# A change to a kernel

A Trainium2 kernel in raw Bass. Each change is traced through the code before it is run; then its result is given, and at the end why.

## The inputs

From the reference program:

~~~python
kernel_name = 'mk_metaformer_d1_conv_nhwc512_r4_fe1062'
_drawn_inputs = setup_inputs
def setup_inputs(seed: int=0):
    np.random.seed(seed)
    _w = jnp.asarray
    def _rec_inputs():
        import jax
        import jax.numpy as jnp
        _gk = jax.random.key(seed)
        x = -0.000125 + 0.9999 * jax.random.normal(jax.random.fold_in(_gk, 1), (16, 16, 16, 128), jnp.float32)
        return x
    x = _rec_inputs()
    def _L0_conv_setup():
        import jax, jax.numpy as jnp
        import numpy as np
        B, H, W, C = (16, 16, 16, 128)
        DIM, VDIM = (64, 64)
        key = jax.random.key(seed)
        ks = jax.random.split(key, 5)
        s = 0.02
        return {'x': jax.random.normal(ks[0], (B, H, W, C), jnp.float32), 'Wq': jax.random.normal(ks[1], (C, DIM), jnp.float32) * s, 'bq': jnp.zeros((DIM,), jnp.float32), 'Wk': jax.random.normal(ks[2], (C, VDIM), jnp.float32) * s, 'bk': jnp.zeros((VDIM,), jnp.float32), 'Wv': jax.random.normal(ks[3], (C, VDIM), jnp.float32) * s, 'bv': jnp.zeros((VDIM,), jnp.float32), 'Wr': jax.random.normal(ks[4], (DIM, C), jnp.float32) * s, 'br': jnp.zeros((C,), jnp.float32)}
    _L0_conv_all = _L0_conv_setup()
    _L0_conv_in = {k: v for k, v in _L0_conv_all.items() if k in ('Wq', 'bq', 'Wk', 'bk', 'Wv', 'bv', 'Wr', 'br')}
    del _L0_conv_all
    def _L0_ffn_setup():
        import jax, jax.numpy as jnp
        import numpy as np
        NUM_EXPERTS = 8
        TOP_K = 2
        key = jax.random.key(seed)
        ks = jax.random.split(key, 6)
        B, S, D, F, E = (2, 512, 128, 384, NUM_EXPERTS)
        scale = 0.02
        return {'x': jax.random.normal(ks[0], (B, S, D), dtype=jnp.float32), 'Wg': jax.random.normal(ks[1], (D, E), dtype=jnp.float32) * scale, 'W1': jax.random.normal(ks[2], (E, D, F), dtype=jnp.float32) * scale, 'W2': jax.random.normal(ks[3], (E, F, D), dtype=jnp.float32) * scale, 'W3': jax.random.normal(ks[4], (E, D, F), dtype=jnp.float32) * scale, 'b3': jax.random.normal(ks[5], (E, F), dtype=jnp.float32) * scale}
    _L0_ffn_all = _L0_ffn_setup()
    _L0_ffn_in = {k: v for k, v in _L0_ffn_all.items() if k in ('Wg', 'W1', 'W2', 'W3', 'b3')}
    del _L0_ffn_all
    return {'x': x, 'L0_conv_Wq': _L0_conv_in['Wq'], 'L0_conv_bq': _L0_conv_in['bq'], 'L0_conv_Wk': _L0_conv_in['Wk'], 'L0_conv_bk': _L0_conv_in['bk'], 'L0_conv_Wv': _L0_conv_in['Wv'], 'L0_conv_bv': _L0_conv_in['bv'], 'L0_conv_Wr': _L0_conv_in['Wr'], 'L0_conv_br': _L0_conv_in['br'], 'L0_ffn_Wg': _L0_ffn_in['Wg'], 'L0_ffn_W1': _L0_ffn_in['W1'], 'L0_ffn_W2': _L0_ffn_in['W2'], 'L0_ffn_W3': _L0_ffn_in['W3'], 'L0_ffn_b3': _L0_ffn_in['b3']}
def setup_inputs(seed=0):
    import zlib
    import numpy as np
    out = dict(_drawn_inputs(seed))
    spreads = {'L0_conv_bq': (0.0, 0.8),
     'L0_conv_bk': (0.0, 0.8),
     'L0_conv_bv': (0.0, 0.8),
     'L0_conv_br': (0.0, 0.1)}
    factors = {'L0_conv_Wq': 8.0,
     'L0_conv_Wk': 8.0,
     'L0_conv_Wv': 8.0,
     'L0_conv_Wr': 8.0,
     'L0_ffn_Wg': 8.0,
     'L0_ffn_W1': 7.884,
     'L0_ffn_W2': 7.832,
     'L0_ffn_W3': 7.863,
     'L0_ffn_b3': 8.0}
    for name, (base, spread) in spreads.items():
        noise = np.random.default_rng([zlib.crc32(name.encode()), seed]).standard_normal(out[name].shape)
        drawn = base * np.exp(spread * noise) if base else spread * noise
        out[name] = jnp.asarray(drawn.astype(out[name].dtype))
    for name, factor in factors.items():
        out[name] = (out[name] * factor).astype(out[name].dtype)
    return out
~~~

## The kernel

This version passes the check below. Parts that the changes do not touch are left out, as marked.

~~~python
from contextlib import ExitStack
import concourse.bass as bass
from concourse import mybir
F32 = mybir.dt.float32
BF16 = mybir.dt.bfloat16
I32 = mybir.dt.int32
U32 = mybir.dt.uint32
ALU = mybir.AluOpType
ACT = mybir.ActivationFunctionType
AX = mybir.AxisListType
P = 128
LN_C_EPS = 1e-6
LN_T_EPS = 1e-5
def ds(start, size):
    return slice(start, start + size) if isinstance(start, int) else bass.ds(start, size)
class Step:
    def __init__(self, pair, offset):
        self.pair, self.offset = pair, offset
        self.par = offset % 2
        self.half = pair + offset // 2
        self.n = pair * 2 + offset
    def shift(self, k):
        return Step(self.pair, self.offset + k)
class Slot:
    def __init__(self, rnd, offset, ring, tiles):
# ... lines 26 to 29 left out
        self.round = rnd + offset // ring
    def shift(self, k):
        return Slot(self.rnd, self.offset + k, self.size, self.tiles)
    def has(self, k):
        return not isinstance(self.n, int) or 0 <= self.n + k < self.tiles
def build(nc, x, Wq, bq, Wk, bk, Wv, bv, Wr, br, Wg, W1, W2, W3, b3, out):
    B, H, W, C = x.shape
    TOK = B * H * W
    NT = TOK // P
    DIM = Wq.shape[1]
    VDIM = Wk.shape[1]
    E, _, F = W1.shape
    TPU = 4
    NU = NT // TPU
    IMG = H * W
    K = 2
    KF = F // P
    REGION = TOK + P
    NS = (K * TOK + E * (P - 1)) // P
    SPARE = NS - K * TOK // P
    ROW = P + 2
    RING = 6
    DEST, WEIGHT = P, P + 1
    assert IMG == 2 * P and C == P and 2 * DIM == P and 2 * VDIM == P and NU % 2 == 0
    x_tok = x.rearrange("b h w c -> (b h w) c").rearrange("(b p s) c -> p b (s c)", p=P, s=2)
    out_tok = out.rearrange("b h w c -> (b h w) c").rearrange("(b p s) c -> p b (s c)", p=P, s=2)
    sorted_rows = nc.dram_tensor("sorted_rows", [E * REGION + SPARE * P, ROW], F32)
    result_rows = nc.dram_tensor("result_rows", [K * TOK + (E + SPARE) * P, P], F32)
    with ExitStack() as ctx:
        def sb(name, shape, dt=F32):
            return ctx.enter_context(nc.sbuf_tensor(name, shape, dt))
        def sem(name):
            return ctx.enter_context(nc.semaphore(name))
        bank = [ctx.enter_context(nc.psum_tensor(f"bank{i}", [P, 512], F32)) for i in range(8)]
# ... lines 64 to 71 left out
        dest_ids = sb("dest_ids", [P, NT, K], I32)
        iota_s = sb("iota_s", [1, NS])
        iota_si = sb("iota_si", [1, NS], I32)
        eps_c = sb("eps_c", [P, 1])
        eps_t = sb("eps_t", [P, 1])
        pad_rows = sb("pad_rows", [P, E + SPARE, ROW])
        wvk = sb("wvk", [P, P])
        bvk = sb("bvk", [P, 1])
# ... lines 80 to 90 left out
        b3_all = sb("b3_all", [P, E, F])
        x_all = sb("x_all", [P, NT, C])
        x1_all = sb("x1_all", [P, NT, C])
        stats_c = sb("stats_c", [P, TPU, 6])
        mv_c = sb("mv_c", [P, TPU, 2])
        stats_t = sb("stats_t", [P, TPU, 6])
        mv_t = sb("mv_t", [P, TPU, 2])
        log_c = sb("log_c", [P, TPU])
        log_t = sb("log_t", [P, TPU])
        r0_c = sb("r0_c", [P, TPU])
        r0_t = sb("r0_t", [P, TPU])
        nt_c = [sb(f"newton_c{i}", [P, TPU]) for i in range(3)]
        nt_t = [sb(f"newton_t{i}", [P, TPU]) for i in range(3)]
        rstd_c = sb("rstd_c", [P, TPU])
        rstd_t = sb("rstd_t", [P, TPU])
        shift_c = sb("shift_c", [P, TPU])
        shift_t = sb("shift_t", [P, TPU])
        xn = [sb(f"xn{i}", [P, TPU, C]) for i in range(2)]
        xn_t = sb("xn_t", [P, TPU * P])
        col_max = sb("col_max", [P, 2])
# ... lines 111 to 163 left out
        wqr_ps = sem("wqr_ps")
        wqr_sb = sem("wqr_sb")
        x_in = [sem(f"x_in{i}") for i in range(2)]
        lnc_stats = sem("lnc_stats")
        lnc_r0 = sem("lnc_r0")
        lnc_rstd = sem("lnc_rstd")
        xn_ready = sem("xn_ready")
        xnt_ps = sem("xnt_ps")
        xnt_sb = sem("xnt_sb")
# ... lines 173 to 181 left out
        mix_sb = sem("mix_sb")
        attn_ps = sem("attn_ps")
        x1_ready = sem("x1_ready")
        lnt_stats = sem("lnt_stats")
        lnt_r0 = sem("lnt_r0")
        lnt_rstd = sem("lnt_rstd")
        tn_ready = sem("tn_ready")
        tnt_ps = sem("tnt_ps")
        tnt_sb = sem("tnt_sb")
# ... lines 191 to 196 left out
        scattered = [sem(f"scattered{i}") for i in range(2)]
        bn_c_steps = sem("bn_c_steps")
        bn_t_steps = sem("bn_t_steps")
        newton_c_steps = sem("newton_c_steps")
        newton_t_steps = sem("newton_t_steps")
        max_steps = sem("max_steps")
        sum_steps = sem("sum_steps")
        pick_steps = sem("pick_steps")
        weight_steps = sem("weight_steps")
        place_steps = sem("place_steps")
        table_steps = sem("table_steps")
        log_c_steps = sem("log_c_steps")
        log_t_steps = sem("log_t_steps")
        pool_steps = sem("pool_steps")
        waited_dve = sem("waited_dve")
        waited_pool = sem("waited_pool")
        counts_ps = sem("counts_ps")
# ... lines 214 to 231 left out
        res_ready = sem("res_ready")
        out_done = [sem(f"out_done{i}") for i in range(2)]
        POOL_CONSTS = 7
        SCATTERS = K * TPU
        block = ctx.enter_context(nc.Block())
        def at_least(eng, semaphore, value):
            if not (isinstance(value, int) and value <= 0):
                eng.wait_ge(semaphore, value)
        def wait_in_front(eng, own, *waits):
            for semaphore, value in waits:
                eng.wait_ge(semaphore, value)
            eng.sem_inc(own, 1)
        def run_slots(eng, step, before=None):
# ... lines 245 to 255 left out
        def _(sp):
            def load_x(u):
                at_least(sp, x_in[u.par], u.half * 16)
                sp.dma_start(x_all[:, ds(u.n * TPU, TPU), :].rearrange("p (b s) c -> p b (s c)", s=2),
                             x_tok[:, ds(u.n * 2, 2), :]).then_inc(x_in[u.par], 16)
            load_x(Step(0, 0))
            load_x(Step(0, 1))
            with sp.Fori(1, NU // 2) as q:
                load_x(Step(q, 0))
                load_x(Step(q, 1))
            sp.dma_start(w1[:], W1.rearrange("e c f -> c e f")).then_inc(expert_in, 16)
            sp.dma_start(w3[:], W3.rearrange("e c f -> c e f")).then_inc(expert_in, 16)
            sp.dma_start(w2[:], W2.rearrange("e (k p) d -> p e k d", p=P)).then_inc(expert_in, 16)
            sp.dma_start(b3_all[:].rearrange("p e f -> p (e f)"),
                         b3.rearrange("e f -> (e f)").partition_broadcast(P)).then_inc(expert_in, 16)
            sp.wait_ge(pool_consts, POOL_CONSTS)
            for i in range(SPARE):
                first = E * REGION + i * P
                sp.dma_start(sorted_rows[first:first + P, :], pad_rows[:, E + i, :]).then_inc(pads_in, 16)
            sp.wait_ge(count_ready, 1)
            for e in range(E):
                n_rows = sp.value_load(count_i[0:1, e:e + 1], min_val=0, max_val=TOK)
                sp.dma_start(sorted_rows[ds(n_rows + e * REGION, P), :], pad_rows[:, e, :]).then_inc(pads_in, 16)
            sp.wait_ge(pads_in, 16 * (E + SPARE))
            for i in range(2):
                sp.wait_ge(scattered[i], 16 * SCATTERS * (NU // 2))
            sp.wait_ge(table_ready, 1)
            def load_rows(q, b):
                s = q * RING + b
                at_least(sp, y_out[b], q * 16)
                first = sp.value_load(slot_row[0:1, ds(s, 1)], min_val=0, max_val=E * REGION + (SPARE - 1) * P)
                sp.dma_start(xs[b][:], sorted_rows[ds(first, P), :]).then_inc(xs_in[b], 16)
            for b in range(RING):
                load_rows(0, b)
            with sp.Fori(1, NS // RING) as q:
                for b in range(RING):
                    load_rows(q, b)
            for b in range(NS % RING):
                load_rows(NS // RING, b)
            for b in range(RING):
                sp.wait_ge(y_out[b], 16 * ((NS - b + RING - 1) // RING))
            def load_results(u):
                at_least(sp, res_ready, u.n - 1)
                for k, y in ((0, y0), (1, y1)):
                    src = result_rows[ds(u.n * TPU * P + k * TOK, TPU * P), :]
                    sp.dma_start(y[u.par][:].rearrange("p (b m) -> p b m", b=2),
                                 src.rearrange("(b p s) c -> p b (s c)", p=P, s=2)).then_inc(y_in[u.par], 16)
            load_results(Step(0, 0))
            load_results(Step(0, 1))
            with sp.Fori(1, NU // 2) as q:
                load_results(Step(q, 0))
                load_results(Step(q, 1))
        @block.tensor
        def _(pe):
# ... lines 310 to 320 left out
            def project_kv(u):
                pe.wait_ge(xnt_sb, u.n + 1)
                at_least(pe, exp_done, u.n)
                nc.tensor.matmul(bank[1][:], wvk[:], xn_t[:], start=True, stop=True).then_inc(kv_ps, 1)
# ... lines 325 to 339 left out
            def mix_channels(u):
                pe.wait_ge(xk_sb, u.n + 1)
                if isinstance(u.n, int) and u.n == 0:
                    pe.wait_ge(wqr_sb, 2)
                for m in range(2):
                    o = bank[3][0:VDIM, P + m * C:P + (m + 1) * C]
                    nc.tensor.matmul(o, xk[:, m * VDIM:(m + 1) * VDIM], wqr[:], start=True, stop=False)
                    last = nc.tensor.matmul(o, ones_row[:, 0:VDIM], bqr_row[:], start=False, stop=True)
                last.then_inc(mix_ps, 1)
            def attend(u):
                pe.wait_ge(mix_sb, u.n + 1)
                at_least(pe, x1_ready, u.n)
                for t in range(TPU):
                    m, s = t // 2, t % 2
                    o = bank[4][:, t * C:(t + 1) * C]
                    nc.tensor.matmul(o, probs[0:VDIM, m, s * P:(s + 1) * P], mix[:, m * C:(m + 1) * C],
                                     start=True, stop=False)
                    last = nc.tensor.matmul(o, ones_row[:], br_row[:], start=False, stop=True)
                last.then_inc(attn_ps, 1)
            def transpose_tn(u):
                pe.wait_ge(tn_ready, u.n + 1)
                at_least(pe, tnt_sb, u.n)
                for t in range(TPU):
# ... lines 363 to 371 left out
            def rank(u):
                pe.wait_ge(member_ready, u.n + 1)
                o = bank[7]
                nc.tensor.matmul(o[:, 0:TPU * E], earlier[:], member[:].rearrange("p t e -> p (t e)"),
                                 start=True, stop=False)
                nc.tensor.matmul(o[:, 0:TPU * E].rearrange("p (t e) -> p t e", e=E), all_ones[:],
                                 seen[:].unsqueeze(1).broadcast_to([P, TPU, E]), start=False, stop=False)
                for t in range(TPU - 1):
                    rest = TPU - 1 - t
                    last = nc.tensor.matmul(o[:, (t + 1) * E:TPU * E].rearrange("p (t e) -> p t e", e=E), all_ones[:],
                                            member[:, t:t + 1, :].broadcast_to([P, rest, E]),
                                            start=False, stop=(rest == 1))
                last.then_inc(rank_ps, 1)
# ... lines 385 to 393 left out
            attend(u)
            def both(u):
                old = u.shift(-1)
                transpose_xn(u)
                project_kv(u)
                transpose_tn(old)
                transpose_probs(u)
                route(old)
                weigh_tokens(u)
                mix_channels(u)
                attend(u)
                rank(old)
            with pe.Fori(0, NU // 2 - 1) as q:
                both(Step(q, 1))
                both(Step(q, 2))
            both(Step(0, NU - 1))
# ... lines 410 to 412 left out
            rank(u)
            pe.wait_ge(rows_ready, NU)
            nc.tensor.matmul(bank[7][:, 0:E], all_ones[:], seen[:], start=True, stop=True).then_inc(counts_ps, 1)
            pe.wait_ge(table_ready, 1)
            pe.wait_ge(expert_in, 64)
            def transpose_rows(s, b):
                pe.wait_ge(xs_in[b], 16 * s.round + 16)
                at_least(pe, xst_sb, s.n)
                nc.tensor.transpose(bank[0][:, 0:P], xs[b][:, 0:P], ident[:]).then_inc(xst_ps, 1)
            def up(s):
# ... lines 423 to 425 left out
                w = w1[:, ds(e, 1), :].rearrange("p a f -> p (a f)")
                nc.tensor.matmul(bank[1 + s.par][:, 0:F], xs_t[s.par][:], w, start=True, stop=True).then_inc(h_ps, 1)
                at_least(pe, gate_ready, s.n - 1)
                w = w3[:, ds(e, 1), :].rearrange("p a f -> p (a f)")
                nc.tensor.matmul(bank[3 + s.par][:, 0:F], xs_t[s.par][:], w, start=True, stop=True).then_inc(g_ps, 1)
            def transpose_act(s):
                pe.wait_ge(act_ready, s.n + 1)
# ... lines 433 to 457 left out
        def _(act):
            for dst, src in ((wvk[:, 0:VDIM], Wv), (wvk[:, VDIM:P], Wk), (wq[:], Wq), (wr[:], Wr), (wg[:], Wg),
                             (bvk[0:VDIM, :], bv.unsqueeze(1)), (bvk[VDIM:P, :], bk.unsqueeze(1)),
                             (bq_col[:], bq.unsqueeze(1)), (br_row[:], br.unsqueeze(0))):
                act.dma_start(dst, src).then_inc(small_in, 16)
            def seed_c(u):
                act.wait_ge(lnc_stats, u.n + 1)
                nc.scalar.activation(log_c[:], mv_c[:, :, 1], ACT.Ln, bias=eps_c[:, 0:1]).then_inc(log_c_steps, 1)
                act.wait_ge(log_c_steps, u.n + 1)
                nc.scalar.activation(r0_c[:], log_c[:], ACT.Exp, scale=-0.5).then_inc(lnc_r0, 1)
            def seed_t(u):
                act.wait_ge(lnt_stats, u.n + 1)
                nc.scalar.activation(log_t[:], mv_t[:, :, 1], ACT.Ln, bias=eps_t[:, 0:1]).then_inc(log_t_steps, 1)
                act.wait_ge(log_t_steps, u.n + 1)
                nc.scalar.activation(r0_t[:], log_t[:], ACT.Exp, scale=-0.5).then_inc(lnt_r0, 1)
            def copy_products():
                act.wait_ge(wq_t_ps, 1)
                nc.scalar.activation(wq_t[:], bank[4][0:DIM, 0:P], ACT.Copy).then_inc(wq_t_sb, 1)
                act.wait_ge(wqr_ps, 2)
                nc.scalar.activation(wqr[:], bank[5][:, 0:C], ACT.Copy).then_inc(wqr_sb, 1)
                nc.scalar.activation(bqr_row[:], bank[6][0:1, 0:C], ACT.Copy).then_inc(wqr_sb, 1)
            def normalise_x(u):
                act.wait_ge(lnc_rstd, u.n + 1)
                at_least(act, xk_ps, u.n - 1)
                for t in range(TPU):
                    last = nc.scalar.activation(xn[u.par][:, t, :],
                                                x_all[:, ds(u.n * TPU + t, 1), :].rearrange("p a c -> p (a c)"),
                                                ACT.Identity, bias=shift_c[:, t:t + 1], scale=rstd_c[:, t:t + 1])
                last.then_inc(xn_ready, 1)
            def copy_xnt(u):
                act.wait_ge(xnt_ps, u.n + 1)
                at_least(act, kv_ps, u.n)
                nc.scalar.activation(xn_t[:], bank[0][:], ACT.Copy).then_inc(xnt_sb, 1)
            def exp_kv(u):
                act.wait_ge(kv_bias, u.n + 1)
                at_least(act, probs_ready, u.n)
                for m in range(2):
                    last = nc.scalar.activation(exps[:, m, :], bank[1][:, m * IMG:(m + 1) * IMG], ACT.Exp,
                                                bias=exp_bias[:, m:m + 1], accum_out=exp_sum[:, m:m + 1])
                last.then_inc(exp_done, 1)
            def copy_pk(u):
                act.wait_ge(pk_ps, u.n + 1)
                at_least(act, xk_ps, u.n)
                nc.scalar.activation(pk[:], bank[2][:].rearrange("p (t v) -> p t v", t=TPU)[:, :, VDIM:P],
                                     ACT.Copy).then_inc(pk_sb, 1)
            def copy_xk(u):
                act.wait_ge(xk_ps, u.n + 1)
                at_least(act, mix_ps, u.n)
                nc.scalar.activation(xk[:], bank[3][:, 0:P], ACT.Copy).then_inc(xk_sb, 1)
            def copy_mix(u):
                act.wait_ge(mix_ps, u.n + 1)
                at_least(act, attn_ps, u.n)
                nc.scalar.activation(mix[:], bank[3][0:VDIM, P:P + 2 * C], ACT.Copy).then_inc(mix_sb, 1)
            def normalise_t(u):
                act.wait_ge(lnt_rstd, u.n + 1)
                at_least(act, scattered[u.par], u.half * (16 * SCATTERS))
                for t in range(TPU):
                    last = nc.scalar.activation(
                        row_buf[u.par][:, t, :, 0:C],
                        x1_all[:, ds(u.n * TPU + t, 1), :].broadcast_to([P, K, C]),
                        ACT.Identity, bias=shift_t[:, t:t + 1], scale=rstd_t[:, t:t + 1])
                last.then_inc(tn_ready, 1)
            def copy_tnt(u):
                act.wait_ge(tnt_ps, u.n + 1)
                at_least(act, logits_ps, u.n)
                nc.scalar.activation(tn_t[:], bank[5][:], ACT.Copy).then_inc(tnt_sb, 1)
            def exp_gap(u):
                act.wait_ge(gap_ready, u.n + 1)
                nc.scalar.activation(gap_exp[:], gap[:], ACT.Exp).then_inc(gap_exp_ready, 1)
            act.wait_ge(dve_consts, 1)
            u = Step(0, 0)
            seed_c(u)
            normalise_x(u)
            copy_xnt(u)
            exp_kv(u)
            copy_products()
            seed_c(u.shift(1))
            copy_pk(u)
            copy_xk(u)
            copy_mix(u)
            normalise_x(u.shift(1))
            def both(u, more=True):
                old, new = u.shift(-1), u.shift(1)
                copy_xnt(u)
                seed_t(old)
                exp_kv(u)
                normalise_t(old)
                if more:
                    seed_c(new)
                copy_pk(u)
                copy_tnt(old)
                copy_xk(u)
                copy_mix(u)
                exp_gap(old)
                if more:
                    normalise_x(new)
            with act.Fori(0, NU // 2 - 1) as q:
                both(Step(q, 1))
                both(Step(q, 2))
            both(Step(0, NU - 1), more=False)
            u = Step(0, NU - 1)
            seed_t(u)
            normalise_t(u)
            copy_tnt(u)
            exp_gap(u)
            def copy_rows_t(s):
                act.wait_ge(xst_ps, s.n + 1)
                at_least(act, g_ps, s.n - 1)
                nc.scalar.activation(xs_t[s.par][:], bank[0][:, 0:P], ACT.Copy).then_inc(xst_sb, 1)
            def silu(s):
                act.wait_ge(h_ps, s.n + 1)
                at_least(act, act_ready, s.n - 1)
                nc.scalar.activation(silu_h[s.par][:], bank[1 + s.par][:, 0:F], ACT.Silu).then_inc(silu_ready, 1)
            def copy_act_t(s):
                act.wait_ge(actt_ps, s.n + 1)
                at_least(act, y_ps, s.n - 1)
                nc.scalar.activation(act_t[s.par][:], bank[5 + s.par][:, 0:F], ACT.Copy).then_inc(actt_sb, 1)
            def scale_result(s):
                act.wait_ge(y_ps, s.n + 1)
                at_least(act, y_out[s.ring], s.round * 16)
                nc.scalar.activation(ys[s.ring][:], bank[7][:, 0:C], ACT.Copy,
                                     scale=xs[s.ring][:, WEIGHT:WEIGHT + 1]).then_inc(y_sb, 1)
            def step(s):
                if s.has(1):
# ... lines 582 to 589 left out
            def store(u):
                act.wait_ge(res_ready, u.n + 1)
                act.dma_start(out_tok[:, ds(u.n * 2, 2), :],
                              res[u.par][:].rearrange("p (b m) -> p b m", b=2)).then_inc(out_done[u.par], 16)
# ... lines 594 to 596 left out
            for i in range(2):
                act.wait_ge(out_done[i], 16 * (NU // 2))
        @block.vector
        def _(dve):
            nc.vector.memset(eps_c[:], LN_C_EPS)
            nc.vector.memset(eps_t[:], LN_T_EPS)
            nc.vector.memset(seen[:], 0.0)
            nc.vector.memset(ones_row[:], 1.0)
            nc.vector.memset(all_ones[:], 1.0).then_inc(dve_consts, 1)
# ... lines 606 to 608 left out
            nc.vector.tensor_copy(iota_s[:], iota_si[:]).then_inc(dve_consts, 1)
            def after(ins, semaphore, value):
                ins.then_inc(semaphore, 1)
                dve.wait_ge(semaphore, value)
            def stats_of_x(u):
                wait_in_front(dve, waited_dve, (x_in[u.par], u.half * 16 + 16))
                for t in range(TPU):
                    last = nc.vector.bn_stats(stats_c[:, t, :],
                                              x_all[:, ds(u.n * TPU + t, 1), :].rearrange("p a c -> p (a c)"))
                last.then_inc(bn_c_steps, 1)
                wait_in_front(dve, waited_dve, (bn_c_steps, u.n + 1))
                for t in range(TPU):
                    last = nc.vector.bn_aggr(mv_c[:, t, :], stats_c[:, t, :])
                last.then_inc(lnc_stats, 1)
            def stats_of_x1(u):
                wait_in_front(dve, waited_dve, (x1_ready, u.n + 1))
                for t in range(TPU):
                    last = nc.vector.bn_stats(stats_t[:, t, :],
                                              x1_all[:, ds(u.n * TPU + t, 1), :].rearrange("p a c -> p (a c)"))
                last.then_inc(bn_t_steps, 1)
                wait_in_front(dve, waited_dve, (bn_t_steps, u.n + 1))
                for t in range(TPU):
                    last = nc.vector.bn_aggr(mv_t[:, t, :], stats_t[:, t, :])
                last.then_inc(lnt_stats, 1)
            def newton(u, mv, eps, r0, tmp, rstd, shift, own, done):
                after(nc.vector.tensor_tensor(tmp[0][:], r0[:], r0[:], ALU.mult), own, u.n * 4 + 1)
                after(nc.vector.scalar_tensor_tensor(out=tmp[1][:], in0=mv[:, :, 1], scalar=eps, in1=tmp[0][:],
                                                     op0=ALU.add, op1=ALU.mult), own, u.n * 4 + 2)
                after(nc.vector.tensor_scalar(tmp[2][:], tmp[1][:], -0.5, 1.5, ALU.mult, ALU.add), own, u.n * 4 + 3)
                after(nc.vector.tensor_tensor(rstd[:], r0[:], tmp[2][:], ALU.mult), own, u.n * 4 + 4)
                nc.vector.scalar_tensor_tensor(out=shift[:], in0=mv[:, :, 0], scalar=-1.0, in1=rstd[:],
                                               op0=ALU.mult, op1=ALU.mult).then_inc(done, 1)
            def rstd_of_x(u):
                dve.wait_ge(lnc_r0, u.n + 1)
                at_least(dve, xn_ready, u.n)
                newton(u, mv_c, LN_C_EPS, r0_c, nt_c, rstd_c, shift_c, newton_c_steps, lnc_rstd)
            def rstd_of_x1(u):
                dve.wait_ge(lnt_r0, u.n + 1)
                at_least(dve, tn_ready, u.n)
                newton(u, mv_t, LN_T_EPS, r0_t, nt_t, rstd_t, shift_t, newton_t_steps, lnt_rstd)
            def max_kv(u):
                dve.wait_ge(kv_ps, u.n + 1)
                after(nc.vector.tensor_reduce(col_max[:], bank[1][:].rearrange("p (m n) -> p m n", m=2), AX.X,
                                              ALU.max), max_steps, u.n * 2 + 1)
                after(nc.vector.tensor_scalar(neg_max[:], col_max[:], bvk[:, 0:1], -1.0, ALU.add, ALU.mult),
                      max_steps, u.n * 2 + 2)
                nc.vector.tensor_scalar(exp_bias[:], neg_max[:], bvk[:, 0:1], None, ALU.add).then_inc(kv_bias, 1)
            def normalise_probs(u):
                dve.wait_ge(exp_done, u.n + 1)
                after(nc.vector.reciprocal(inv_sum[:], exp_sum[:]), sum_steps, u.n + 1)
                at_least(dve, attn_ps, u.n)
                for m in range(2):
                    last = nc.vector.tensor_scalar(probs[:, m, :], exps[:, m, :], inv_sum[:, m:m + 1], None, ALU.mult)
                last.then_inc(probs_ready, 1)
            def add_x(u):
                dve.wait_ge(attn_ps, u.n + 1)
                nc.vector.tensor_tensor(x1_all[:, ds(u.n * TPU, TPU), :],
                                        bank[4][:].rearrange("p (t c) -> p t c", t=TPU),
                                        x_all[:, ds(u.n * TPU, TPU), :], ALU.add).then_inc(x1_ready, 1)
            def choose(u):
                wait_in_front(dve, waited_dve, (logits_ps, u.n + 1))
                for t in range(TPU):
                    last = nc.vector.max(top[:, t, :], bank[6][:, t * E:(t + 1) * E])
                after(last, pick_steps, u.n * 3 + 1)
                nc.vector.tensor_tensor(gap[:], top[:, :, 1], top[:, :, 0], ALU.subtract).then_inc(gap_ready, 1)
                for t in range(TPU):
                    last = nc.vector.max_index(top_idx[:, t, :], top[:, t, :], bank[6][:, t * E:(t + 1) * E])
                after(last, pick_steps, u.n * 3 + 2)
                after(nc.vector.tensor_tensor(
                    chosen[:], iota_e[:].unsqueeze(1).unsqueeze(1).broadcast_to([P, K, TPU, E]),
                    top_idx[:, :, 0:K].rearrange("p t k -> p k t").unsqueeze(3).broadcast_to([P, K, TPU, E]),
                    ALU.is_equal), pick_steps, u.n * 3 + 3)
                nc.vector.tensor_tensor(member[:], chosen[:, 0], chosen[:, 1], ALU.add).then_inc(member_ready, 1)
            def weigh_and_place(u):
                rows_i = row_buf[u.par][:].bitcast(I32)
                at_least(dve, scattered[u.par], u.half * (16 * SCATTERS))
                nc.vector.tensor_copy(rows_i[:, :, :, DEST], dest_ids[:, ds(u.n * TPU, TPU), :])
                dve.wait_ge(gap_exp_ready, u.n + 1)
                after(nc.vector.tensor_scalar(gap_den[:], gap_exp[:], 1.0, None, ALU.add), weight_steps, u.n * 2 + 1)
                after(nc.vector.reciprocal(row_buf[u.par][:, :, 0, WEIGHT], gap_den[:]), weight_steps, u.n * 2 + 2)
                nc.vector.tensor_tensor(row_buf[u.par][:, :, 1, WEIGHT], gap_exp[:], row_buf[u.par][:, :, 0, WEIGHT],
                                        ALU.mult)
                dve.wait_ge(rank_ps, u.n + 1)
                after(nc.vector.tensor_tensor(place[:], bank[7][:, 0:TPU * E].rearrange("p (t e) -> p t e", e=E),
                                              region[:].unsqueeze(1).broadcast_to([P, TPU, E]), ALU.add),
                      place_steps, u.n * 3 + 1)
                after(nc.vector.tensor_tensor(place_of[:].rearrange("p (k t) e -> p k t e", k=K), chosen[:],
                                              place[:].unsqueeze(1).broadcast_to([P, K, TPU, E]), ALU.mult),
                      place_steps, u.n * 3 + 2)
                with nc.allow_low_precision("whole numbers below 2^24, and sums of up to four ones"):
                    nc.vector.tensor_reduce(position[u.par][:], place_of[:], AX.X, ALU.add)
                    after(nc.vector.tensor_reduce(member_sum[:], member[:].rearrange("p t e -> p e t"), AX.X, ALU.add),
                          place_steps, u.n * 3 + 3)
                nc.vector.tensor_tensor(seen[:], seen[:], member_sum[:], ALU.add).then_inc(rows_ready, 1)
            u = Step(0, 0)
            stats_of_x(u)
            rstd_of_x(u)
            dve.wait_ge(small_in, 16 * 9)
            max_kv(u)
            stats_of_x(u.shift(1))
            normalise_probs(u)
            rstd_of_x(u.shift(1))
            add_x(u)
            def both(u, more=True):
                old, new = u.shift(-1), u.shift(1)
                stats_of_x1(old)
                max_kv(u)
                rstd_of_x1(old)
                if more:
                    stats_of_x(new)
                normalise_probs(u)
                if more:
                    rstd_of_x(new)
                choose(old)
                add_x(u)
                weigh_and_place(old)
            with dve.Fori(0, NU // 2 - 1) as q:
                both(Step(q, 1))
                both(Step(q, 2))
            both(Step(0, NU - 1), more=False)
            u = Step(0, NU - 1)
            stats_of_x1(u)
            rstd_of_x1(u)
            choose(u)
            weigh_and_place(u)
            chain = [0]
            def link(ins):
                chain[0] += 1
                after(ins, table_steps, chain[0])
# ... lines 738 to 757 left out
            nc.vector.scalar_tensor_tensor(out=slot_row[:], in0=slot_in[:], scalar=float(P), in1=slot_base[:],
                                           op0=ALU.mult, op1=ALU.add).then_inc(table_ready, 1)
            dve.wait_ge(table_ready, 1)
            dve.wait_ge(expert_in, 64)
            def gated(s):
                e = dve.value_load(slot_expert[0:1, ds(s.n, 1)], min_val=0, max_val=E - 1)
                dve.wait_ge(g_ps, s.n + 1)
                nc.vector.tensor_tensor(gate[s.par][:], bank[3 + s.par][:, 0:F],
                                        b3_all[:, ds(e, 1), :].rearrange("p a f -> p (a f)"),
                                        ALU.add).then_inc(gate_ready, 1)
                dve.wait_ge(gate_ready, s.n + 1)
                dve.wait_ge(silu_ready, s.n + 1)
                at_least(dve, actt_ps, s.n - 1)
                nc.vector.tensor_tensor(act_rows[s.par][:], silu_h[s.par][:], gate[s.par][:],
                                        ALU.mult).then_inc(act_ready, 1)
            def step(s):
                if s.has(0):
                    gated(s)
            run_slots(dve, step)
            def combine(u):
                dve.wait_ge(y_in[u.par], u.half * 32 + 32)
                nc.vector.tensor_tensor(half_sum[u.par][:], y0[u.par][:], y1[u.par][:], ALU.add).then_inc(half_ready, 1)
                dve.wait_ge(half_ready, u.n + 1)
                at_least(dve, out_done[u.par], u.half * 16)
# ... lines 782 to 790 left out
        def _(pool):
            nc.gpsimd.memset(ident[:], 0.0)
            nc.gpsimd.memset(earlier[:], 1.0)
            nc.gpsimd.memset(pad_rows[:], 0.0).then_inc(pool_steps, 1)
            pool.wait_ge(pool_steps, 1)
            nc.gpsimd.affine_select(out=ident[:], in_=ident[:], compare_op=ALU.not_equal, fill=1.0, base=0,
                                    pattern=[[-1, P]], channel_multiplier=1).then_inc(pool_consts, 1)
            nc.gpsimd.affine_select(out=earlier[:], in_=earlier[:], compare_op=ALU.is_gt, fill=0.0, base=0,
                                    pattern=[[1, P]], channel_multiplier=-1).then_inc(pool_consts, 1)
            nc.gpsimd.iota(iota_ei[:], [[1, E]], base=0, channel_multiplier=0).then_inc(pool_consts, 1)
            nc.gpsimd.iota(region_i[:], [[REGION, E]], base=0, channel_multiplier=0).then_inc(pool_consts, 1)
            nc.gpsimd.iota(dest_ids[:].rearrange("p (b s) k -> p b s k", s=2), [[2 * P, NT // 2], [1, 2], [TOK, K]],
                           base=0, channel_multiplier=2).then_inc(pool_consts, 1)
            nc.gpsimd.iota(iota_si[:], [[1, NS]], base=0, channel_multiplier=0).then_inc(pool_consts, 1)
            nc.gpsimd.iota(pad_rows[:].bitcast(I32)[:, :, DEST], [[P, E + SPARE]], base=K * TOK,
                           channel_multiplier=1).then_inc(pool_consts, 1)
            def scatter_rows(u):
                wait_in_front(pool, waited_pool, (tn_ready, u.n + 1), (rows_ready, u.n + 1))
                for k in range(K):
                    for t in range(TPU):
                        c = k * TPU + t
                        nc.gpsimd.indirect_dma_start(
                            out=sorted_rows.ap(),
                            out_offset=bass.IndirectOffsetOnAxis(ap=position[u.par][:, c:c + 1], axis=0),
                            in_=row_buf[u.par][:, t, k, :], in_offset=None).then_inc(scattered[u.par], 16)
            with pool.Fori(0, NU // 2) as q:
                scatter_rows(Step(q, 0))
                scatter_rows(Step(q, 1))
            def scatter_results(s):
                wait_in_front(pool, waited_pool, (y_sb, s.n + 1))
                nc.gpsimd.indirect_dma_start(
                    out=result_rows.ap(),
                    out_offset=bass.IndirectOffsetOnAxis(ap=xs[s.ring][:].bitcast(I32)[:, DEST:DEST + 1], axis=0),
                    in_=ys[s.ring][:], in_offset=None).then_inc(y_out[s.ring], 16)
            with pool.Fori(0, NS // RING) as q:
                for o in range(RING):
                    scatter_results(Slot(q, o, RING, NS))
            for n in range(NS // RING * RING, NS):
                scatter_results(Slot(0, n, RING, NS))
INPUTS = ("x", "L0_conv_Wq", "L0_conv_bq", "L0_conv_Wk", "L0_conv_bk", "L0_conv_Wv", "L0_conv_bv", "L0_conv_Wr",
          "L0_conv_br", "L0_ffn_Wg", "L0_ffn_W1", "L0_ffn_W2", "L0_ffn_W3", "L0_ffn_b3")
def kernel(**inputs):
# ... lines 833 to 837 left out
    for name in INPUTS:
        a = np.ascontiguousarray(inputs[name])
        arrays[f"{name}_dram"] = a
        args.append(nc.dram_tensor(f"{name}_dram", a.shape, mybir.dt.from_np(a.dtype), kind="ExternalInput").ap())
    out = nc.dram_tensor("out_dram", inputs["x"].shape, F32, kind="ExternalOutput").ap()
# ... lines 843 to 846 left out
~~~

## The check

Each version is built for the chip and then run in the instruction-level simulator with its race detector on. The run must end, and the outputs must be finite and agree with the reference within bounds. A version can fail by a data race, a semaphore race, a deadlock, NaN or inf, wrong values, a read of memory that it has not written, or a refusal by the build. The simulator fills memory that was never written with NaN and refuses most reads of bytes that still belong to an earlier tile.

## Change 1, to the kernel above

~~~diff
--- before.py
+++ after.py
@@ -48,7 +48,7 @@
     NS = (K * TOK + E * (P - 1)) // P
     SPARE = NS - K * TOK // P
     ROW = P + 2
-    RING = 6
+    RING = 10
     DEST, WEIGHT = P, P + 1
     assert IMG == 2 * P and C == P and 2 * DIM == P and 2 * VDIM == P and NU % 2 == 0
     x_tok = x.rearrange("b h w c -> (b h w) c").rearrange("(b p s) c -> p b (s c)", p=P, s=2)
@@ -72,8 +72,7 @@
         dest_ids = sb("dest_ids", [P, NT, K], I32)
         iota_s = sb("iota_s", [1, NS])
         iota_si = sb("iota_si", [1, NS], I32)
-        eps_c = sb("eps_c", [P, 1])
-        eps_t = sb("eps_t", [P, 1])
+        eps = sb("eps", [P, 2, TPU])
         pad_rows = sb("pad_rows", [P, E + SPARE, ROW])
         wvk = sb("wvk", [P, P])
         bvk = sb("bvk", [P, 1])
@@ -91,20 +90,16 @@
         b3_all = sb("b3_all", [P, E, F])
         x_all = sb("x_all", [P, NT, C])
         x1_all = sb("x1_all", [P, NT, C])
-        stats_c = sb("stats_c", [P, TPU, 6])
-        mv_c = sb("mv_c", [P, TPU, 2])
-        stats_t = sb("stats_t", [P, TPU, 6])
-        mv_t = sb("mv_t", [P, TPU, 2])
-        log_c = sb("log_c", [P, TPU])
-        log_t = sb("log_t", [P, TPU])
-        r0_c = sb("r0_c", [P, TPU])
-        r0_t = sb("r0_t", [P, TPU])
-        nt_c = [sb(f"newton_c{i}", [P, TPU]) for i in range(3)]
-        nt_t = [sb(f"newton_t{i}", [P, TPU]) for i in range(3)]
-        rstd_c = sb("rstd_c", [P, TPU])
-        rstd_t = sb("rstd_t", [P, TPU])
-        shift_c = sb("shift_c", [P, TPU])
-        shift_t = sb("shift_t", [P, TPU])
+        stats = sb("stats", [P, 2, TPU, 6])
+        mean_var = sb("mean_var", [P, 2, TPU, 2])
+        var_eps = sb("var_eps", [P, 2, TPU])
+        var_half = sb("var_half", [P, 2, TPU], I32)
+        seed = sb("seed", [P, 2, TPU], I32)
+        square = sb("square", [P, 2, TPU])
+        product = sb("product", [P, 2, TPU])
+        root = [sb(f"root{i}", [P, 2, TPU]) for i in range(2)]
+        rstd = sb("rstd", [P, 2, TPU])
+        shift = sb("shift", [P, 2, TPU])
         xn = [sb(f"xn{i}", [P, TPU, C]) for i in range(2)]
         xn_t = sb("xn_t", [P, TPU * P])
         col_max = sb("col_max", [P, 2])
@@ -164,9 +159,7 @@
         wqr_ps = sem("wqr_ps")
         wqr_sb = sem("wqr_sb")
         x_in = [sem(f"x_in{i}") for i in range(2)]
-        lnc_stats = sem("lnc_stats")
-        lnc_r0 = sem("lnc_r0")
-        lnc_rstd = sem("lnc_rstd")
+        rstd_ready = sem("rstd_ready")
         xn_ready = sem("xn_ready")
         xnt_ps = sem("xnt_ps")
         xnt_sb = sem("xnt_sb")
@@ -182,9 +175,6 @@
         mix_sb = sem("mix_sb")
         attn_ps = sem("attn_ps")
         x1_ready = sem("x1_ready")
-        lnt_stats = sem("lnt_stats")
-        lnt_r0 = sem("lnt_r0")
-        lnt_rstd = sem("lnt_rstd")
         tn_ready = sem("tn_ready")
         tnt_ps = sem("tnt_ps")
         tnt_sb = sem("tnt_sb")
@@ -197,16 +187,13 @@
         scattered = [sem(f"scattered{i}") for i in range(2)]
         bn_c_steps = sem("bn_c_steps")
         bn_t_steps = sem("bn_t_steps")
-        newton_c_steps = sem("newton_c_steps")
-        newton_t_steps = sem("newton_t_steps")
+        rstd_steps = sem("rstd_steps")
         max_steps = sem("max_steps")
         sum_steps = sem("sum_steps")
         pick_steps = sem("pick_steps")
         weight_steps = sem("weight_steps")
         place_steps = sem("place_steps")
         table_steps = sem("table_steps")
-        log_c_steps = sem("log_c_steps")
-        log_t_steps = sem("log_t_steps")
         pool_steps = sem("pool_steps")
         waited_dve = sem("waited_dve")
         waited_pool = sem("waited_pool")
@@ -232,6 +219,7 @@
         res_ready = sem("res_ready")
         out_done = [sem(f"out_done{i}") for i in range(2)]
         POOL_CONSTS = 7
+        RSTD_STEPS = 12
         SCATTERS = K * TPU
         block = ctx.enter_context(nc.Block())
         def at_least(eng, semaphore, value):
@@ -403,7 +391,9 @@
                 mix_channels(u)
                 attend(u)
                 rank(old)
-            with pe.Fori(0, NU // 2 - 1) as q:
+            both(Step(0, 1))
+            both(Step(0, 2))
+            with pe.Fori(1, NU // 2 - 1) as q:
                 both(Step(q, 1))
                 both(Step(q, 2))
             both(Step(0, NU - 1))
@@ -460,16 +450,6 @@
                              (bvk[0:VDIM, :], bv.unsqueeze(1)), (bvk[VDIM:P, :], bk.unsqueeze(1)),
                              (bq_col[:], bq.unsqueeze(1)), (br_row[:], br.unsqueeze(0))):
                 act.dma_start(dst, src).then_inc(small_in, 16)
-            def seed_c(u):
-                act.wait_ge(lnc_stats, u.n + 1)
-                nc.scalar.activation(log_c[:], mv_c[:, :, 1], ACT.Ln, bias=eps_c[:, 0:1]).then_inc(log_c_steps, 1)
-                act.wait_ge(log_c_steps, u.n + 1)
-                nc.scalar.activation(r0_c[:], log_c[:], ACT.Exp, scale=-0.5).then_inc(lnc_r0, 1)
-            def seed_t(u):
-                act.wait_ge(lnt_stats, u.n + 1)
-                nc.scalar.activation(log_t[:], mv_t[:, :, 1], ACT.Ln, bias=eps_t[:, 0:1]).then_inc(log_t_steps, 1)
-                act.wait_ge(log_t_steps, u.n + 1)
-                nc.scalar.activation(r0_t[:], log_t[:], ACT.Exp, scale=-0.5).then_inc(lnt_r0, 1)
             def copy_products():
                 act.wait_ge(wq_t_ps, 1)
                 nc.scalar.activation(wq_t[:], bank[4][0:DIM, 0:P], ACT.Copy).then_inc(wq_t_sb, 1)
@@ -477,12 +457,12 @@
                 nc.scalar.activation(wqr[:], bank[5][:, 0:C], ACT.Copy).then_inc(wqr_sb, 1)
                 nc.scalar.activation(bqr_row[:], bank[6][0:1, 0:C], ACT.Copy).then_inc(wqr_sb, 1)
             def normalise_x(u):
-                act.wait_ge(lnc_rstd, u.n + 1)
+                act.wait_ge(rstd_ready, u.n + 1)
                 at_least(act, xk_ps, u.n - 1)
                 for t in range(TPU):
                     last = nc.scalar.activation(xn[u.par][:, t, :],
                                                 x_all[:, ds(u.n * TPU + t, 1), :].rearrange("p a c -> p (a c)"),
-                                                ACT.Identity, bias=shift_c[:, t:t + 1], scale=rstd_c[:, t:t + 1])
+                                                ACT.Identity, bias=shift[:, 0, t:t + 1], scale=rstd[:, 0, t:t + 1])
                 last.then_inc(xn_ready, 1)
             def copy_xnt(u):
                 act.wait_ge(xnt_ps, u.n + 1)
@@ -509,13 +489,13 @@
                 at_least(act, attn_ps, u.n)
                 nc.scalar.activation(mix[:], bank[3][0:VDIM, P:P + 2 * C], ACT.Copy).then_inc(mix_sb, 1)
             def normalise_t(u):
-                act.wait_ge(lnt_rstd, u.n + 1)
+                act.wait_ge(rstd_ready, u.n + 3)
                 at_least(act, scattered[u.par], u.half * (16 * SCATTERS))
                 for t in range(TPU):
                     last = nc.scalar.activation(
                         row_buf[u.par][:, t, :, 0:C],
                         x1_all[:, ds(u.n * TPU + t, 1), :].broadcast_to([P, K, C]),
-                        ACT.Identity, bias=shift_t[:, t:t + 1], scale=rstd_t[:, t:t + 1])
+                        ACT.Identity, bias=shift[:, 1, t:t + 1], scale=rstd[:, 1, t:t + 1])
                 last.then_inc(tn_ready, 1)
             def copy_tnt(u):
                 act.wait_ge(tnt_ps, u.n + 1)
@@ -526,12 +506,10 @@
                 nc.scalar.activation(gap_exp[:], gap[:], ACT.Exp).then_inc(gap_exp_ready, 1)
             act.wait_ge(dve_consts, 1)
             u = Step(0, 0)
-            seed_c(u)
             normalise_x(u)
             copy_xnt(u)
             exp_kv(u)
             copy_products()
-            seed_c(u.shift(1))
             copy_pk(u)
             copy_xk(u)
             copy_mix(u)
@@ -539,11 +517,8 @@
             def both(u, more=True):
                 old, new = u.shift(-1), u.shift(1)
                 copy_xnt(u)
-                seed_t(old)
                 exp_kv(u)
                 normalise_t(old)
-                if more:
-                    seed_c(new)
                 copy_pk(u)
                 copy_tnt(old)
                 copy_xk(u)
@@ -551,12 +526,13 @@
                 exp_gap(old)
                 if more:
                     normalise_x(new)
-            with act.Fori(0, NU // 2 - 1) as q:
+            both(Step(0, 1))
+            both(Step(0, 2))
+            with act.Fori(1, NU // 2 - 1) as q:
                 both(Step(q, 1))
                 both(Step(q, 2))
             both(Step(0, NU - 1), more=False)
             u = Step(0, NU - 1)
-            seed_t(u)
             normalise_t(u)
             copy_tnt(u)
             exp_gap(u)
@@ -598,8 +574,9 @@
                 act.wait_ge(out_done[i], 16 * (NU // 2))
         @block.vector
         def _(dve):
-            nc.vector.memset(eps_c[:], LN_C_EPS)
-            nc.vector.memset(eps_t[:], LN_T_EPS)
+            nc.vector.memset(eps[:, 0], LN_C_EPS)
+            nc.vector.memset(eps[:, 1], LN_T_EPS)
+            nc.vector.memset(mean_var[:], 0.0)
             nc.vector.memset(seen[:], 0.0)
             nc.vector.memset(ones_row[:], 1.0)
             nc.vector.memset(all_ones[:], 1.0).then_inc(dve_consts, 1)
@@ -613,39 +590,47 @@
             def stats_of_x(u):
                 wait_in_front(dve, waited_dve, (x_in[u.par], u.half * 16 + 16))
                 for t in range(TPU):
-                    last = nc.vector.bn_stats(stats_c[:, t, :],
+                    last = nc.vector.bn_stats(stats[:, 0, t, :],
                                               x_all[:, ds(u.n * TPU + t, 1), :].rearrange("p a c -> p (a c)"))
                 last.then_inc(bn_c_steps, 1)
-                wait_in_front(dve, waited_dve, (bn_c_steps, u.n + 1))
-                for t in range(TPU):
-                    last = nc.vector.bn_aggr(mv_c[:, t, :], stats_c[:, t, :])
-                last.then_inc(lnc_stats, 1)
+                wait_in_front(dve, waited_dve, (bn_c_steps, u.n * 2 + 1))
+                for t in range(TPU):
+                    last = nc.vector.bn_aggr(mean_var[:, 0, t, :], stats[:, 0, t, :])
+                last.then_inc(bn_c_steps, 1)
             def stats_of_x1(u):
                 wait_in_front(dve, waited_dve, (x1_ready, u.n + 1))
                 for t in range(TPU):
-                    last = nc.vector.bn_stats(stats_t[:, t, :],
+                    last = nc.vector.bn_stats(stats[:, 1, t, :],
                                               x1_all[:, ds(u.n * TPU + t, 1), :].rearrange("p a c -> p (a c)"))
                 last.then_inc(bn_t_steps, 1)
-                wait_in_front(dve, waited_dve, (bn_t_steps, u.n + 1))
-                for t in range(TPU):
-                    last = nc.vector.bn_aggr(mv_t[:, t, :], stats_t[:, t, :])
-                last.then_inc(lnt_stats, 1)
-            def newton(u, mv, eps, r0, tmp, rstd, shift, own, done):
-                after(nc.vector.tensor_tensor(tmp[0][:], r0[:], r0[:], ALU.mult), own, u.n * 4 + 1)
-                after(nc.vector.scalar_tensor_tensor(out=tmp[1][:], in0=mv[:, :, 1], scalar=eps, in1=tmp[0][:],
-                                                     op0=ALU.add, op1=ALU.mult), own, u.n * 4 + 2)
-                after(nc.vector.tensor_scalar(tmp[2][:], tmp[1][:], -0.5, 1.5, ALU.mult, ALU.add), own, u.n * 4 + 3)
-                after(nc.vector.tensor_tensor(rstd[:], r0[:], tmp[2][:], ALU.mult), own, u.n * 4 + 4)
-                nc.vector.scalar_tensor_tensor(out=shift[:], in0=mv[:, :, 0], scalar=-1.0, in1=rstd[:],
-                                               op0=ALU.mult, op1=ALU.mult).then_inc(done, 1)
-            def rstd_of_x(u):
-                dve.wait_ge(lnc_r0, u.n + 1)
-                at_least(dve, xn_ready, u.n)
-                newton(u, mv_c, LN_C_EPS, r0_c, nt_c, rstd_c, shift_c, newton_c_steps, lnc_rstd)
-            def rstd_of_x1(u):
-                dve.wait_ge(lnt_r0, u.n + 1)
-                at_least(dve, tn_ready, u.n)
-                newton(u, mv_t, LN_T_EPS, r0_t, nt_t, rstd_t, shift_t, newton_t_steps, lnt_rstd)
+                wait_in_front(dve, waited_dve, (bn_t_steps, u.n * 2 + 1))
+                for t in range(TPU):
+                    last = nc.vector.bn_aggr(mean_var[:, 1, t, :], stats[:, 1, t, :])
+                last.then_inc(bn_t_steps, 1)
+            def find_rstd(m, of_x=True, of_x1=True):
+                if of_x:
+                    dve.wait_ge(bn_c_steps, m.n * 2 + 2)
+                at_least(dve, xn_ready, m.n if of_x else NU)
+                if of_x1:
+                    dve.wait_ge(bn_t_steps, m.n * 2 - 2)
+                    at_least(dve, tn_ready, m.n - 2)
+                first = m.n * RSTD_STEPS
+                after(nc.vector.tensor_tensor(var_eps[:], mean_var[:, :, :, 1], eps[:], ALU.add), rstd_steps, first + 1)
+                after(nc.vector.tensor_single_scalar(var_half[:], var_eps[:].bitcast(I32), 1, ALU.arith_shift_right),
+                      rstd_steps, first + 2)
+                after(nc.vector.tensor_scalar(seed[:], var_half[:], -1.0, float(0x5f3759df), ALU.mult, ALU.add),
+                      rstd_steps, first + 3)
+                r = seed[:].bitcast(F32)
+                for i in range(3):
+                    after(nc.vector.tensor_tensor(square[:], r, r, ALU.mult), rstd_steps, first + 3 * i + 4)
+                    after(nc.vector.scalar_tensor_tensor(out=product[:], in0=var_eps[:], scalar=-0.5, in1=square[:],
+                                                         op0=ALU.mult, op1=ALU.mult), rstd_steps, first + 3 * i + 5)
+                    better = (root[0], root[1], rstd)[i]
+                    after(nc.vector.scalar_tensor_tensor(out=better[:], in0=product[:], scalar=1.5, in1=r,
+                                                         op0=ALU.add, op1=ALU.mult), rstd_steps, first + 3 * i + 6)
+                    r = better[:]
+                nc.vector.scalar_tensor_tensor(out=shift[:], in0=mean_var[:, :, :, 0], scalar=-1.0, in1=rstd[:],
+                                               op0=ALU.mult, op1=ALU.mult).then_inc(rstd_ready, 1)
             def max_kv(u):
                 dve.wait_ge(kv_ps, u.n + 1)
                 after(nc.vector.tensor_reduce(col_max[:], bank[1][:].rearrange("p (m n) -> p m n", m=2), AX.X,
@@ -702,33 +687,33 @@
                 nc.vector.tensor_tensor(seen[:], seen[:], member_sum[:], ALU.add).then_inc(rows_ready, 1)
             u = Step(0, 0)
             stats_of_x(u)
-            rstd_of_x(u)
+            find_rstd(u, of_x1=False)
             dve.wait_ge(small_in, 16 * 9)
             max_kv(u)
             stats_of_x(u.shift(1))
             normalise_probs(u)
-            rstd_of_x(u.shift(1))
+            find_rstd(u.shift(1), of_x1=False)
             add_x(u)
             def both(u, more=True):
                 old, new = u.shift(-1), u.shift(1)
-                stats_of_x1(old)
-                max_kv(u)
-                rstd_of_x1(old)
                 if more:
                     stats_of_x(new)
+                stats_of_x1(old)
+                find_rstd(new, of_x=more)
+                max_kv(u)
                 normalise_probs(u)
-                if more:
-                    rstd_of_x(new)
                 choose(old)
                 add_x(u)
                 weigh_and_place(old)
-            with dve.Fori(0, NU // 2 - 1) as q:
+            both(Step(0, 1))
+            both(Step(0, 2))
+            with dve.Fori(1, NU // 2 - 1) as q:
                 both(Step(q, 1))
                 both(Step(q, 2))
             both(Step(0, NU - 1), more=False)
             u = Step(0, NU - 1)
             stats_of_x1(u)
-            rstd_of_x1(u)
+            find_rstd(u.shift(2), of_x=False)
             choose(u)
             weigh_and_place(u)
             chain = [0]
~~~

### Trace

1. The diff, hunk by hunk.
- `RING` goes from 6 to 10: the ring index and round of `xs`, `ys`, `xs_in`, `y_out`.
- `eps_c`/`eps_t` become `eps [P,2,TPU]`.
- The paired statistics tiles become `stats`, `mean_var`, `var_eps`, `var_half` and `seed` (I32), `square`, `product`, `root`, `rstd`, `shift`, with x in half 0 and x1 in half 1.
- The `lnc_*`, `lnt_*`, `newton_*` and `log_*` semaphores go; `rstd_ready` and `rstd_steps` come; `RSTD_STEPS = 12`.
- PE, ACT and DVE run `both` for steps 1 and 2 before a `Fori(1, NU // 2 - 1)`.
- ACT loses `seed_c` and `seed_t`; `normalise_x` and `normalise_t` wait on `rstd_ready`.
- DVE gets new memsets, two increments per statistics call on `bn_c_steps`/`bn_t_steps`, `find_rstd`, and a new order in `both`.

2. Constants. TOK = 4096, NT = 32, NU = 8, NS = 9208 // 128 = 71, SPARE = 7. The old loop ran q = 0..2, steps 1..6. The new code runs 1, 2, then q = 1, 2 giving 3, 4, 5, 6, then 7. Each step occurs once on all three engines.

3. Do the `rstd_steps` values match the increments? `find_rstd(m)` has `after` at first + 1, 2, 3, then 3i+4, 3i+5, 3i+6 for i = 0..2, ending at 12. Calls come with m = 0, 1, then `new` = 2..8, then `u.shift(2)` = 9. First is 0, 12, 24, ..., 108, so every wait meets precisely the preceding increment.

4. `rstd_ready` rises once per call, so it is m+1 after call m. `normalise_x(u)` waits for u+1, call u. `normalise_t(u)` waits for u+3, call u+2. Call m = u+2 is made in `both(u+1)`, whose `old` is u, after `stats_of_x1(u)`. For the tail, `normalise_t(7)` needs 10, from call 9.

5. Are the inputs of `find_rstd` complete? At m = 2: `bn_c_steps` ≥ 6, three x units at two increments each; `bn_t_steps` ≥ 2, x1 unit 0 done. At m = 5: 12 and 8, meaning x units 0..5 and x1 units 0..3. At m = 8: no new x, `bn_t_steps` ≥ 14, seven x1 units. At m = 9: 16, all eight. The inner waits `u.n * 2 + 1` meet the `bn_stats` increment of that unit, since the previous pair brought 2u.

6. Can call m overwrite `rstd` or `shift` while ACT reads them? Half 0 was last read for x unit m-1, and `xn_ready` ≥ m covers it; at m = 8 and 9 the value is NU = 8. Half 1 was published at call m-1 for x1 unit m-3, and `tn_ready` ≥ m-2 covers it. At m = 2 the value is int 0 and is skipped, correctly. Rewriting half 0 at m = 8 happens after all x reads.

7. The ACT blocks removed held the waits `lnc_stats`, `lnt_stats` and the log steps. ACT reads of `x_all` still follow the DVE wait on `x_in`, through `bn_c_steps` and `rstd_ready`; reads of `x1_all` follow `x1_ready` the same way.

8. Could the joined computation produce a cycle?
- DVE in `both(1)`: call 2 needs `xn_ready` ≥ 2. ACT runs `normalise_x(1)` before its `both(1)` and needs only call 1. Its preceding copies need PE products and `normalise_probs(0)`, which precede call 1's wait. `copy_mix(0)` needs no later DVE work.
- ACT `normalise_t(0)` needs call 2, which DVE makes before `max_kv(1)`. ACT `exp_kv(1)` stands before it and needs `max_kv(1)`; DVE reaches that without needing `tn_ready`.
- DVE in `both(2)`: call 3 needs `xn_ready` ≥ 3 and `tn_ready` ≥ 1. `normalise_x(2)` ends ACT's `both(1)`, after `exp_gap(0)`, whose `gap_ready` comes from `choose(0)` in DVE's `both(1)`.
- DVE in `both(7)`: call 8 needs `xn_ready` ≥ 8, from `normalise_x(7)` at the end of ACT `both(6)`, and `tn_ready` ≥ 6, from `normalise_t(5)` there. Call 9 needs `tn_ready` ≥ 7, from `normalise_t(6)`, which waits `rstd_ready` ≥ 9, call 8.
No cycle appears among the printed lines.

9. Same-engine hazards on DVE. The final `shift` instruction reads `mean_var` and is not awaited by DVE. Does the next `bn_aggr` overwrite it too soon? Between them stand `bn_stats` and a wait on its own increment. The Trainium skill on TensorE's queue states that VectorE is strict FIFO, so that later completion covers the earlier read. `stats` is rewritten only after its `bn_aggr` was awaited in the preceding `find_rstd`. `var_eps`, `square`, `product` and `root` are in an awaited chain.

10. First reads. At m = 0 and 1 half 1 of `mean_var` is read before any x1 statistics. `memset(mean_var[:], 0.0)` wrote it, and both `eps` halves are written; the waits on `bn_c_steps` 1 and 2 follow those memsets in the DVE queue. The root of 1e-5 is finite and half 1 goes unused then.

11. Arithmetic. The shift is on int32 bits, which the Trainium skill's raw-bit mode treats exactly. The next instruction converts to fp32: for a variance near 1, about -532676608 + 1597463007, rounded by at most some 64 units against a mantissa of 2^23, a relative error near 1e-5. The result is about 1.065e9, inside int32. At variance 1e-6 the halved pattern is smaller and the sum stays under 1597463007, below 2^31. Newton: product = -0.5·v·r², then (product+1.5)·r. An error near 3.4% falls to 0.2%, 5e-6, then fp32 rounding. `shift` is -mean·rstd. The values hold.

12. Operands. `mean_var[:, :, :, 1]` is [P,2,4], as are `eps` and all outputs. `shift[:, 0, t:t+1]` is [P,1]. All lie in SBUF from partition 0, with 4-byte types. How the builder encodes the integer immediate 1 is not printed; `tensor_single_scalar` with a shift is taken as given.

13. `RING` = 10. SP: slots 0..9, `Fori(1, 7)` covers 10..69, tail `load_rows(7, 0)` is slot 70. Pool: `Fori(0, 7)` and then n = 70, ring 0. The closing wait is 16·(80 // 10) = 128 for b = 0 and 16·7 for b = 1..9, matching. The ring is even, so parity by offset is unchanged. Four more slots add about 4·(520+512) = 4128 bytes per partition if `xs` and `ys` follow RING; the printed large tiles (16 KiB ×2, 12 KiB ×4, 7.8 KiB) are far from the limit.

14. Does the remainder matter? It falls from 5 to 1, and `has` returns true for any symbolic n. From symbolic slot 69 a lookahead of one reaches slot 70, which exists; a lookahead of two would reach 71 and hang. ACT prints `if s.has(1)`; `run_slots` and the PE `step` are left out, so this cannot be settled. The printed part shows nothing beyond one.

15. PSUM. The moved statistics and `find_rstd` work on DVE touches only SBUF. `max_kv` still waits on `kv_ps` and `project_kv` on `exp_done`; `rank(u)` still waits on `member_ready`, issued by DVE after its previous read of bank 7.

16. Weighing. The riskiest new access is the overwrite of the shared `rstd`/`shift`, closed by `at_least(dve, xn_ready, m.n if of_x else NU)` and `at_least(dve, tn_ready, m.n - 2)`. The residual doubts are the unseen `run_slots` at remainder 1 and the builder's handling of the integer operations. The forecast is a pass.

Verdict before the run: it passes the check (chance of passing: 82 in 100).

### Result

The version passed the check.

## Why change 1 passed

A near version failed with a data race:

~~~text
RaceCondition: Single-core race (core 0)
WRITE(rstd) without proper synchronization with prior op READ(rstd) which is Activation instruction #119, but this WRITE is only synchronized with Activation instructions through #118.
Prior Instruction I-2691 : ACT Activation out=[dt.float32@xn1_set:[[512, 128], [1, 128]]] in=[dt.float32@x_all_set:R[Activation_tmp_2689][[4096, 128], [1, 128]], dt.float32@shift_set:[[8, 128], [1, 1]], dt.float32@rstd_set:[[8, 128], [1, 1]], 0] func=ActivationFunctionType.Identity 
[cut]
~~~

From that version to this one:

~~~diff
--- before.py
+++ after.py
@@ -611,5 +611,5 @@
                 if of_x:
                     dve.wait_ge(bn_c_steps, m.n * 2 + 2)
-                    at_least(dve, xn_ready, m.n)
+                at_least(dve, xn_ready, m.n if of_x else NU)
                 if of_x1:
                     dve.wait_ge(bn_t_steps, m.n * 2 - 2)
~~~

The easiest break is call 8, `find_rstd(new, of_x=more)` with `more=False`. It has no new x unit, yet it rewrites all of `rstd[:]` and `shift[:]`, half 0 included. `normalise_x(7)` reads half 0 at the end of ACT's `both` for unit 6. `at_least(dve, xn_ready, m.n if of_x else NU)` demands 8, the increment of that very unit.

In the near version the `xn_ready` wait stood under `if of_x:`, so call 8 skipped it. Its remaining waits reach ACT no further than `tn_ready` 6, from `normalise_t(5)`; DVE had also seen `gap_exp_ready` 6, from `exp_gap(5)`, the activation just before `normalise_x(7)`. The message fits: a read of `rstd` writing `xn1`, the odd buffer, is #119, while the write is synchronised through #118. Counting ACT's 9 DMA starts and 109 activations makes `exp_gap(5)` #118, so #119 is likely the first activation of `normalise_x(7)`.

The deciding rule comes from the code and the message: a write of a whole shared tile must be ordered after ACT's last read of either half. Half 1 is covered by `at_least(dve, tn_ready, m.n - 2)`.

On a chip. No chip run of this version is shown, and a pass in the simulator leaves that open.

The trace in hindsight. The forecast was right. Step 6 decided it, giving the value 8 for calls 8 and 9 and naming half 0 at call 8; step 16 chose the same access and line.

Step 11 is false in "which the Trainium skill's raw-bit mode treats exactly": that section lists AND, OR, XOR and logical shifts as exact, and this is `ALU.arith_shift_right`. Step 13 is false in "7.8 KiB": `pad_rows` is 15·130·4 = 7800 bytes, about 7.6 KiB.

Step 12 took the integer immediate as given, and step 14 left the remainder of 1 open because `run_slots` and the PE `step` are not printed. The pass settles both for the checker only. The cycle check in step 8 rested on the printed lines alone, and the run met no deadlock.

To carry over. When two per-unit tiles are merged into one that each call writes whole, check the calls that carry new data for only one half: they still need the wait for the other half's last reader, with its value worked out at the final trips.
